# First full raw-Bass kernel for the two-layer graph recommender: embedding gather, looped edge aggregation by one-hot matmul, dense layers, scores and log-softmax

A Trainium2 kernel in raw Bass, reviewed for correctness before it was run.

## The reference

~~~python
import numpy as np
import jax
import jax.numpy as jnp
def _softmax(x, axis=-1):
    return jax.nn.softmax(x, axis=axis)
def _gelu(x):
    return jax.nn.gelu(x, approximate=True)
def _silu(x):
    return jax.nn.silu(x)
def _sigmoid(x):
    return jax.nn.sigmoid(x)
def _layernorm(x, axis=-1, eps=1e-05):
    m = jnp.mean(x, axis=axis, keepdims=True)
    v = jnp.var(x, axis=axis, keepdims=True)
    return (x - m) / jnp.sqrt(v + eps)
def _scatter_add(tgt, idx, src, axis=0):
    return tgt.at[idx].add(src)
def _segment_sum(src, seg, n):
    return jax.ops.segment_sum(src, seg, n)
kernel_name = 'mk_rec_standalone_d1_rec_r8_3b5bcd'
def setup_inputs(seed: int=0):
    np.random.seed(seed)
    _w = jnp.asarray
    def _rec_inputs():
        import jax
        import jax.numpy as jnp
        _rk = jax.random.key(seed)
        r_user_indices = jax.random.randint(jax.random.fold_in(_rk, 1), (2048,), 0, 1000, jnp.int32)
        return r_user_indices
    r_user_indices = _rec_inputs()
    def _L0_rec_setup():
        import jax, jax.numpy as jnp
        import numpy as np
        U, I, D, L, NNZ = (1000, 2000, 64, 2, 96000)
        N = U + I
        key = jax.random.key(seed)
        ks = jax.random.split(key, 10)
        return {'user_indices': jnp.arange(U, dtype=jnp.int64) if jax.config.jax_enable_x64 else jnp.arange(U, dtype=jnp.int32), 'item_indices': jnp.arange(I, dtype=jnp.int32), 'adj_rows': jax.random.randint(ks[0], (NNZ,), 0, N, dtype=jnp.int32), 'adj_cols': jax.random.randint(ks[1], (NNZ,), 0, N, dtype=jnp.int32), 'adj_vals': jax.random.uniform(ks[2], (NNZ,), dtype=jnp.float32), 'user_emb': 0.1 * jax.random.normal(ks[3], (U, D), dtype=jnp.float32), 'item_emb': 0.1 * jax.random.normal(ks[4], (I, D), dtype=jnp.float32), 'gc_W': 0.05 * jax.random.normal(ks[5], (L, D, D), dtype=jnp.float32), 'gc_b': jnp.zeros((L, D), dtype=jnp.float32), 'bi_W': 0.05 * jax.random.normal(ks[6], (L, D, D), dtype=jnp.float32), 'bi_b': jnp.zeros((L, D), dtype=jnp.float32)}
    _L0_rec_all = _L0_rec_setup()
    _L0_rec_in = {k: v for k, v in _L0_rec_all.items() if k in ('item_indices', 'adj_rows', 'adj_cols', 'adj_vals', 'user_emb', 'item_emb', 'gc_W', 'gc_b', 'bi_W', 'bi_b')}
    del _L0_rec_all
    return {'r_user_indices': r_user_indices, 'L0_rec_item_indices': _L0_rec_in['item_indices'], 'L0_rec_adj_rows': _L0_rec_in['adj_rows'], 'L0_rec_adj_cols': _L0_rec_in['adj_cols'], 'L0_rec_adj_vals': _L0_rec_in['adj_vals'], 'L0_rec_user_emb': _L0_rec_in['user_emb'], 'L0_rec_item_emb': _L0_rec_in['item_emb'], 'L0_rec_gc_W': _L0_rec_in['gc_W'], 'L0_rec_gc_b': _L0_rec_in['gc_b'], 'L0_rec_bi_W': _L0_rec_in['bi_W'], 'L0_rec_bi_b': _L0_rec_in['bi_b']}
def reference(r_user_indices, L0_rec_item_indices, L0_rec_adj_rows, L0_rec_adj_cols, L0_rec_adj_vals, L0_rec_user_emb, L0_rec_item_emb, L0_rec_gc_W, L0_rec_gc_b, L0_rec_bi_W, L0_rec_bi_b):
    import jax
    import jax.numpy as jnp
    def _L0_rec_ref(user_indices, item_indices, adj_rows, adj_cols, adj_vals, user_emb, item_emb, gc_W, gc_b, bi_W, bi_b):
        import jax, jax.numpy as jnp
        import numpy as np
        U, I, D, L, NNZ = (1000, 2000, 64, 2, 96000)
        N = U + I
        ego = jnp.concatenate([user_emb[user_indices], item_emb[item_indices]], axis=0)
        n_nodes = ego.shape[0]
        all_embeddings = [ego]
        n_layers = gc_W.shape[0]
        for l in range(n_layers):
            side = jax.ops.segment_sum(adj_vals[:, None] * ego[adj_cols], adj_rows, num_segments=n_nodes)
            sum_emb = jax.nn.leaky_relu(side @ gc_W[l].T + gc_b[l], negative_slope=0.01)
            bi_emb = jax.nn.leaky_relu(ego * side @ bi_W[l].T + bi_b[l], negative_slope=0.01)
            ego = sum_emb + bi_emb
            all_embeddings.append(ego)
        all_emb = jnp.concatenate(all_embeddings, axis=1)
        n_users = user_indices.shape[0]
        u_g = all_emb[:n_users]
        i_g = all_emb[n_users:]
        scores = u_g @ i_g.T
        return jax.nn.log_softmax(scores, axis=1)
    y = _L0_rec_ref(r_user_indices, L0_rec_item_indices, L0_rec_adj_rows, L0_rec_adj_cols, L0_rec_adj_vals, L0_rec_user_emb, L0_rec_item_emb, L0_rec_gc_W, L0_rec_gc_b, L0_rec_bi_W, L0_rec_bi_b)
    return y
_drawn_inputs = setup_inputs
def setup_inputs(seed=0):
    import zlib
    import numpy as np
    out = dict(_drawn_inputs(seed))
    spreads = {'L0_rec_gc_b': (0.0, 0.1), 'L0_rec_bi_b': (0.0, 0.1)}
    factors = {}
    for name, (base, spread) in spreads.items():
        noise = np.random.default_rng([zlib.crc32(name.encode()), seed]).standard_normal(out[name].shape)
        drawn = base * np.exp(spread * noise) if base else spread * noise
        out[name] = jnp.asarray(drawn.astype(out[name].dtype))
    for name, factor in factors.items():
        out[name] = (out[name] * factor).astype(out[name].dtype)
    return out
~~~

## The kernel

A first version; none has passed the check yet.

The kernel gathers user and item embeddings into a feature-major layout and a node-major DRAM table. For each of the two layers it loops over 750 tiles of 128 edges: it gathers source rows by index, scales them by the edge value, and accumulates the segment sum in all eight PSUM banks with a one-hot matmul. A block-diagonal weight applies both dense branches in one matmul, and a stacked identity adds their leaky-ReLU halves. Scores are then formed per 128 users from the three concatenated embeddings, and log-softmax is taken straight out of PSUM with double-buffered stores.

~~~python
from contextlib import ExitStack
import concourse.bass as bass
from concourse import mybir
ALU = mybir.AluOpType
ACT = mybir.ActivationFunctionType
AX = mybir.AxisListType
F32 = mybir.dt.float32
BF16 = mybir.dt.bfloat16
I32 = mybir.dt.int32
U32 = mybir.dt.uint32
P = 128
NODE_TILE = 125
BANK = 512
CHUNK = 500
def build(nc, user_idx, item_idx, adj_rows, adj_cols, adj_vals, user_emb, item_emb,
          gc_W, gc_b, bi_W, bi_b, out):
    NU = user_idx.shape[0]
    NI = item_idx.shape[0]
    D = user_emb.shape[1]
    L = gc_W.shape[0]
    N = NU + NI
    UT = NU // P
    IT = -(-NI // P)
    GT = UT + IT
    LAST = NI - (IT - 1) * P
    NT = -(-N // NODE_TILE)
    NCOL = NT * NODE_TILE
    EDGES = adj_rows.shape[0]
    ET = EDGES // P
    CH = [(a, min(CHUNK, NCOL - a)) for a in range(0, NCOL, CHUNK)]
    NCH = len(CH)
    TPC = CHUNK // NODE_TILE
    WIDE = 8 * BANK
    assert N <= WIDE and EDGES % P == 0 and 2 * D == P and L == 2
    with ExitStack() as ctx:
        def sb(name, shape, dt=F32):
            return ctx.enter_context(nc.sbuf_tensor(name, shape, dt))
        def sem(name):
            return ctx.enter_context(nc.semaphore(name))
        ps = ctx.enter_context(nc.psum_tensor("ps", [P, 8, BANK], F32))
        table = nc.dram_tensor("ego_table", [NCOL, D], F32, kind="Internal").ap()
        idx = sb("idx", [P, GT], I32)
        ident = sb("ident", [P, P])
        fold = sb("fold", [P, D])
        wblk = sb("wblk", [P, L, P])
        wT = sb("wT", [P, L, P])
        bias = sb("bias", [P, L])
        gath = sb("gath", [P, GT, D])
        emb01 = sb("emb01", [P, NCOL])
        emb2 = sb("emb2", [D, NCOL])
        ego_nm = sb("ego_nm", [P, NT, D])
        stack = sb("stack", [P, NCOL])
        zb = sb("zb", [P, 2, CHUNK])
        lk = sb("lk", [P, 2, CHUNK])
        rows_i = sb("rows_i", [P, ET], I32)
        cols_i = sb("cols_i", [P, ET], I32)
        rv = sb("rv", [P, ET, 2])
        s_col = sb("s_col", [P, 1], I32)
        s_rv = sb("s_rv", [P, 2])
        s_idx = sb("s_idx", [P, 1], I32)
        s_zero = sb("s_zero", [P, 1], I32)
        s_g = sb("s_g", [P, D])
        s_gv = sb("s_gv", [P, D])
        s_iota = sb("s_iota", [P, WIDE])
        s_oh = sb("s_oh", [P, WIDE])
        sc = sb("sc", [P, UT, 5])
        res = sb("res", [P, 2, NI])
        junk = sb("junk", [P, NI], BF16)
        idx_loaded = sem("idx_loaded")
        w_loaded = sem("w_loaded")
        edges_loaded = sem("edges_loaded")
        consts_ready = sem("consts_ready")
        zeroed = sem("zeroed")
        gathered = sem("gathered")
        tr_ready = sem("tr_ready")
        tr_copied = sem("tr_copied")
        rv_ready = sem("rv_ready")
        nm_ready = sem("nm_ready")
        nm_copied = sem("nm_copied")
        table_written = sem("table_written")
        s_staged = sem("s_staged")
        s_gathered = sem("s_gathered")
        s_scaled = sem("s_scaled")
        s_summed = sem("s_summed")
        side_ready = sem("side_ready")
        stack_ready = sem("stack_ready")
        z_ready = sem("z_ready")
        zb_ready = sem("zb_ready")
        lk_ready = sem("lk_ready")
        e_ready = sem("e_ready")
        e_copied = sem("e_copied")
        score_ready = sem("score_ready")
        max_ready = sem("max_ready")
        exp_ready = sem("exp_ready")
        ln_ready = sem("ln_ready")
        shift_ready = sem("shift_ready")
        res_ready = sem("res_ready")
        stored = [sem("stored0"), sem("stored1")]
        block = ctx.enter_context(nc.Block())
        TG = 4
        NTG = GT // TG
        NMG = -(-NT // 8)
        Q = 4
        QC = NI // Q
        @block.sync
        def _(sp):
            with nc.allow_non_contiguous_dma("indices across partitions"):
                sp.dma_start(idx[:, 0:UT], user_idx.rearrange("(t p) -> p t", p=P)).then_inc(idx_loaded, 16)
                sp.dma_start(idx[:, UT:GT - 1], item_idx[0:(IT - 1) * P].rearrange("(t p) -> p t", p=P)).then_inc(idx_loaded, 16)
                sp.dma_start(idx[0:LAST, GT - 1:GT], item_idx[(IT - 1) * P:NI].rearrange("(p a) -> p a", a=1)).then_inc(idx_loaded, 16)
            sp.dma_start(rows_i[:, :], adj_rows.rearrange("(p t) -> p t", p=P)).then_inc(edges_loaded, 16)
            sp.dma_start(cols_i[:, :], adj_cols.rearrange("(p t) -> p t", p=P)).then_inc(edges_loaded, 16)
            with nc.allow_non_contiguous_dma("values next to rows"):
                sp.dma_start(rv[:, :, 1], adj_vals.rearrange("(p t) -> p t", p=P)).then_inc(edges_loaded, 16)
            sp.wait_ge(zeroed, 1)
            for l in range(L):
                sp.dma_start(wblk[0:D, l, 0:D], gc_W[l]).then_inc(w_loaded, 16)
                sp.dma_start(wblk[D:P, l, D:P], bi_W[l]).then_inc(w_loaded, 16)
                sp.dma_start(bias[0:D, l:l + 1], gc_b[l].rearrange("(p a) -> p a", a=1)).then_inc(w_loaded, 16)
                sp.dma_start(bias[D:P, l:l + 1], bi_b[l].rearrange("(p a) -> p a", a=1)).then_inc(w_loaded, 16)
            for l in range(L):
                sp.wait_ge(nm_copied, NMG)
                if l:
                    sp.wait_ge(e_copied, NCH)
                sp.dma_start(table.rearrange("(t p) d -> p t d", p=NODE_TILE), ego_nm[0:NODE_TILE, :, :]).then_inc(table_written, 16)
            for ut in range(UT):
                sp.wait_ge(res_ready, ut + 1)
                sp.dma_start(out[ut * P:(ut + 1) * P, :], res[:, ut % 2, :]).then_inc(stored[ut % 2], 16)
            for s in range(2):
                sp.wait_ge(stored[s], 16 * (UT // 2))
        @block.gpsimd
        def _(pool):
            nc.gpsimd.memset(ident[:, :], 0.0).then_inc(consts_ready, 1)
            nc.gpsimd.memset(fold[:, :], 0.0).then_inc(consts_ready, 1)
            nc.gpsimd.memset(wblk[:, :, :], 0.0).then_inc(zeroed, 1)
            nc.gpsimd.memset(s_zero[:, :], 0)
            pool.wait_ge(consts_ready, 2)
            nc.gpsimd.affine_select(out=ident[:, :], in_=ident[:, :], compare_op=ALU.not_equal, fill=1.0,
                                    base=0, pattern=[[-1, P]], channel_multiplier=1).then_inc(consts_ready, 1)
            nc.gpsimd.affine_select(out=fold[:, :], in_=fold[:, :], compare_op=ALU.not_equal, fill=1.0,
                                    base=0, pattern=[[-1, D]], channel_multiplier=1).then_inc(consts_ready, 1)
            pool.wait_ge(consts_ready, 4)
            nc.gpsimd.affine_select(out=fold[:, :], in_=fold[:, :], compare_op=ALU.not_equal, fill=1.0,
                                    base=-D, pattern=[[-1, D]], channel_multiplier=1).then_inc(consts_ready, 1)
            nc.gpsimd.iota(s_iota[:, :], pattern=[[1, WIDE]], base=0, channel_multiplier=0,
                           allow_small_or_imprecise_dtypes=True).then_inc(consts_ready, 1)
            pool.wait_ge(idx_loaded, 48)
            for t in range(GT):
                n = LAST if t == GT - 1 else P
                src = user_emb if t < UT else item_emb
                nc.gpsimd.indirect_dma_start(
                    gath[0:n, t, :], None, src,
                    bass.IndirectOffsetOnAxis(ap=idx[0:n, t:t + 1].bitcast(U32), axis=0)).then_inc(gathered, 16)
            for l in range(L):
                pool.wait_ge(table_written, 16 * (l + 1))
                with pool.Fori(0, ET) as t:
                    pool.wait_ge(s_staged, t + (l * ET + 1))
                    nc.gpsimd.tensor_tensor(s_idx[:, :], s_col[:, :], s_zero[:, :], ALU.add)
                    nc.gpsimd.drain()
                    nc.gpsimd.indirect_dma_start(
                        s_g[:, :], None, table,
                        bass.IndirectOffsetOnAxis(ap=s_idx[:, :].bitcast(U32), axis=0)).then_inc(s_gathered, 16)
        @block.tensor
        def _(pe):
            pe.wait_ge(consts_ready, 5)
            pe.wait_ge(gathered, 16 * GT)
            for g in range(NTG):
                for i in range(TG):
                    t = g * TG + i
                    n = LAST if t == GT - 1 else P
                    mm = nc.tensor.transpose(ps[0:D, g, i * P:i * P + n], gath[0:n, t, :], ident[0:n, 0:n])
                mm.then_inc(tr_ready, 1)
            pe.wait_ge(w_loaded, 16 * 4 * L)
            for l in range(L):
                pe.wait_ge(tr_copied, l + 1)
                nc.tensor.transpose(ps[:, l, 0:P], wblk[:, l, :], ident[:, :]).then_inc(tr_ready, 1)
            pe.wait_ge(tr_copied, NTG + L)
            for g in range(NMG):
                for i in range(min(8, NT - g * 8)):
                    a = (g * 8 + i) * NODE_TILE
                    mm = nc.tensor.transpose(ps[0:NODE_TILE, g, i * D:(i + 1) * D], emb01[0:D, a:a + NODE_TILE], ident[0:D, 0:D])
                mm.then_inc(nm_ready, 1)
            for l in range(L):
                def sum_tile(first):
                    for b in range(8):
                        mm = nc.tensor.matmul(ps[0:D, b, :], s_gv[:, :], s_oh[:, b * BANK:(b + 1) * BANK],
                                              start=first, stop=True, skip_group_check=True)
                    mm.then_inc(s_summed, 1)
                pe.wait_ge(nm_copied, NMG)
                if l:
                    pe.wait_ge(e_copied, NCH)
                pe.wait_ge(s_scaled, l * ET + 1)
                sum_tile(True)
                with pe.Fori(1, ET) as t:
                    pe.wait_ge(s_scaled, t + (l * ET + 1))
                    sum_tile(False)
                pe.wait_ge(side_ready, l + 1)
                for k, (a, w) in enumerate(CH):
                    n = l * NCH + k
                    pe.wait_ge(stack_ready, n + 1)
                    if n >= 2:
                        pe.wait_ge(zb_ready, n - 1)
                    nc.tensor.matmul(ps[:, k % 2, 0:w], wT[:, l, :], stack[:, a:a + w], start=True, stop=True).then_inc(z_ready, 1)
                    pe.wait_ge(lk_ready, n + 1)
                    if n >= 2:
                        pe.wait_ge(e_copied, n - 1)
                    mm = nc.tensor.matmul(ps[0:D, 2 + k % 2, 0:w], fold[:, :], lk[:, k % 2, 0:w], start=True, stop=True)
                    if l == 0:
                        for i in range(w // NODE_TILE):
                            mm = nc.tensor.matmul(ps[0:NODE_TILE, 4 + k % 2, i * D:(i + 1) * D], lk[:, k % 2, i * NODE_TILE:(i + 1) * NODE_TILE],
                                                  fold[:, :], start=True, stop=True)
                    mm.then_inc(e_ready, 1)
            pe.wait_ge(e_copied, L * NCH)
            for ut in range(UT):
                if ut >= 2:
                    pe.wait_ge(res_ready, ut - 1)
                for q in range(Q):
                    o = ps[:, (ut % 2) * Q + q, 0:QC]
                    u = slice(ut * P, (ut + 1) * P)
                    i = slice(NU + q * QC, NU + (q + 1) * QC)
                    nc.tensor.matmul(o, emb01[:, u], emb01[:, i], start=True, stop=False)
                    mm = nc.tensor.matmul(o, emb2[:, u], emb2[:, i], start=False, stop=True)
                mm.then_inc(score_ready, 1)
        @block.vector
        def _(dve):
            nc.vector.memset(emb01[0:D, N:NCOL], 0.0)
            for g in range(NTG):
                dve.wait_ge(tr_ready, g + 1)
                w = min(TG * P, N - g * TG * P)
                nc.vector.tensor_copy(emb01[0:D, g * TG * P:g * TG * P + w], ps[0:D, g, 0:w]).then_inc(tr_copied, 1)
            for l in range(L):
                dve.wait_ge(tr_ready, NTG + l + 1)
                nc.vector.tensor_copy(wT[:, l, :], ps[:, l, 0:P]).then_inc(tr_copied, 1)
            for g in range(NMG):
                dve.wait_ge(nm_ready, g + 1)
                n = min(8, NT - g * 8)
                nc.vector.tensor_copy(ego_nm[0:NODE_TILE, g * 8:g * 8 + n, :],
                                      ps[0:NODE_TILE, g, 0:n * D].rearrange("p (t d) -> p t d", d=D)).then_inc(nm_copied, 1)
            dve.wait_ge(edges_loaded, 48)
            nc.vector.tensor_copy(rv[:, :, 0], rows_i[:, :]).then_inc(rv_ready, 1)
            dve.wait_ge(rv_ready, 1)
            dve.wait_ge(consts_ready, 6)
            for l in range(L):
                def stage(t, base):
                    if base is not None:
                        dve.wait_ge(s_summed, base)
                    nc.vector.tensor_copy(s_col[:, :], cols_i[:, bass.ds(t, 1)])
                    nc.vector.tensor_copy(s_rv[:, :], rv[:, bass.ds(t, 1), :].rearrange("p a b -> p (a b)")).then_inc(s_staged, 1)
                def scale(n):
                    dve.wait_ge(s_staged, n)
                    nc.vector.tensor_scalar(s_oh[:, :], s_iota[:, :], s_rv[:, 0:1], None, ALU.is_equal)
                    dve.wait_ge(s_gathered, n * 16)
                    nc.vector.tensor_scalar(s_gv[:, :], s_g[:, :], s_rv[:, 1:2], None, ALU.mult).then_inc(s_scaled, 1)
                stage(0, l * ET if l else None)
                scale(l * ET + 1)
                with dve.Fori(1, ET) as t:
                    stage(t, t + l * ET)
                    scale(t + (l * ET + 1))
                dve.wait_ge(s_summed, (l + 1) * ET)
                nc.vector.memset(stack[0:D, N:NCOL], 0.0)
                nc.vector.tensor_copy(stack[0:D, 0:N], ps[0:D, :, :].rearrange("p b c -> p (b c)")[:, 0:N]).then_inc(side_ready, 1)
                dve.wait_ge(side_ready, l + 1)
                ego = emb01 if l == 0 else emb2
                def mult(k):
                    a, w = CH[k]
                    nc.vector.tensor_tensor(stack[D:P, a:a + w], ego[0:D, a:a + w], stack[0:D, a:a + w], ALU.mult).then_inc(stack_ready, 1)
                mult(0)
                for k, (a, w) in enumerate(CH):
                    n = l * NCH + k
                    if k + 1 < NCH:
                        mult(k + 1)
                    dve.wait_ge(zb_ready, n + 1)
                    if n >= 2:
                        dve.wait_ge(e_ready, n - 1)
                    nc.vector.scalar_tensor_tensor(out=lk[:, k % 2, 0:w], in0=zb[:, k % 2, 0:w], scalar=0.01, in1=zb[:, k % 2, 0:w],
                                                   op0=ALU.mult, op1=ALU.max).then_inc(lk_ready, 1)
                    dve.wait_ge(e_ready, n + 1)
                    if l == 0:
                        nc.vector.tensor_copy(emb01[D:P, a:a + w], ps[0:D, 2 + k % 2, 0:w])
                        t0, nt = a // NODE_TILE, w // NODE_TILE
                        nc.vector.tensor_copy(ego_nm[0:NODE_TILE, t0:t0 + nt, :],
                                              ps[0:NODE_TILE, 4 + k % 2, 0:nt * D].rearrange("p (t d) -> p t d", d=D))
                    nc.vector.tensor_copy(emb2[:, a:a + w], ps[0:D, 2 + k % 2, 0:w]).then_inc(e_copied, 1)
            def row_max(ut):
                dve.wait_ge(score_ready, ut + 1)
                nc.vector.tensor_reduce(sc[:, ut, 0:1], ps[:, ut % 2 * Q:ut % 2 * Q + Q, 0:QC], AX.XY, ALU.max).then_inc(max_ready, 1)
                dve.wait_ge(max_ready, 2 * ut + 1)
                nc.vector.tensor_scalar(sc[:, ut, 1:2], sc[:, ut, 0:1], -1.0, None, ALU.mult).then_inc(max_ready, 1)
            def subtract(ut):
                dve.wait_ge(ln_ready, ut + 1)
                nc.vector.tensor_tensor(sc[:, ut, 4:5], sc[:, ut, 0:1], sc[:, ut, 3:4], ALU.add).then_inc(shift_ready, 1)
                dve.wait_ge(shift_ready, ut + 1)
                if ut >= 2:
                    dve.wait_ge(stored[ut % 2], 16 * (ut // 2))
                nc.vector.tensor_scalar(res[:, ut % 2, :].rearrange("p (q c) -> p q c", q=Q), ps[:, ut % 2 * Q:ut % 2 * Q + Q, 0:QC],
                                        sc[:, ut, 4:5], None, ALU.subtract).then_inc(res_ready, 1)
            for ut in range(UT):
                row_max(ut)
                if ut:
                    subtract(ut - 1)
            subtract(UT - 1)
        @block.scalar
        def _(act):
            for l in range(L):
                for k, (a, w) in enumerate(CH):
                    n = l * NCH + k
                    act.wait_ge(z_ready, n + 1)
                    if n >= 2:
                        act.wait_ge(lk_ready, n - 1)
                    nc.scalar.activation(zb[:, k % 2, 0:w], ps[:, k % 2, 0:w], ACT.Identity, bias=bias[:, l:l + 1]).then_inc(zb_ready, 1)
            for ut in range(UT):
                act.wait_ge(max_ready, 2 * ut + 2)
                if ut:
                    act.wait_ge(exp_ready, ut)
                nc.scalar.activation(junk[:, :].rearrange("p (q c) -> p q c", q=Q), ps[:, ut % 2 * Q:ut % 2 * Q + Q, 0:QC], ACT.Exp,
                                     bias=sc[:, ut, 1:2], accum_out=sc[:, ut, 2:3]).then_inc(exp_ready, 1)
                act.wait_ge(exp_ready, ut + 1)
                nc.scalar.activation(sc[:, ut, 3:4], sc[:, ut, 2:3], ACT.Ln).then_inc(ln_ready, 1)
_INS = ["r_user_indices", "L0_rec_item_indices", "L0_rec_adj_rows", "L0_rec_adj_cols", "L0_rec_adj_vals",
        "L0_rec_user_emb", "L0_rec_item_emb", "L0_rec_gc_W", "L0_rec_gc_b", "L0_rec_bi_W", "L0_rec_bi_b"]
def kernel(**inputs):
    import numpy as np
    import concourse.bacc as bacc
    from concourse.bass_utils import run_bass_kernel_spmd
    nc = bacc.Bacc("TRN2", target_bir_lowering=False, num_devices=1)
    arrays, args = {}, []
    for name in _INS:
        a = np.ascontiguousarray(inputs[name])
        arrays[f"in_{name}"] = a
        args.append(nc.dram_tensor(f"in_{name}", a.shape, mybir.dt.from_np(a.dtype), kind="ExternalInput").ap())
    shape = (inputs["r_user_indices"].shape[0], inputs["L0_rec_item_indices"].shape[0])
    args.append(nc.dram_tensor("out_scores", shape, F32, kind="ExternalOutput").ap())
    build(nc, *args)
    r = run_bass_kernel_spmd(nc, [arrays], core_ids=[0])
    return r.results[0]["out_scores"]
~~~

## The check

The check is the build for the chip, then a run in the instruction-level simulator with its race detector on. The run must end, and the outputs must be finite and agree with the reference within bounds. The ways it can end:

A. it passes
B. a data race: two accesses to the same memory (SBUF, PSUM or DRAM) that nothing orders, a PSUM bank conflict among them
C. a semaphore race: a wait that different increments can meet, or an increment or clear that is not ordered with a wait and can change what the wait sees
D. deadlock or hang: instructions wait on each other for ever, whether the build finds the cycle, the simulator stops, or the run times out
E. NaN or inf turns up in an output or on the way
F. wrong values: finite, but they differ from the reference by more than the check allows
G. a read of memory that was never written or still holds another tile's data, or an access out of bounds
H. the build refuses the kernel: no space, an operand or instruction that the hardware rules do not allow, or a check of the builder such as low-precision accumulation
I. the chip stops the program with an error

## The review, before the run

Sizes: N=4048, NT=33, NCOL=4125, NCH=9 (last chunk 125 wide), GT=32, LAST=80, ET=750. SBUF comes to about 140 KiB per partition and PSUM is exactly eight banks, so space is fine.

**Edge loop, highest risk.** The staging buffers are single, so every trip must be serial.
- Vector waits `s_summed` ≥ t + l·750, writes `s_col` and `s_rv`, and raises `s_staged`.
- Pool waits `t + (l*ET+1)`, copies to `s_idx`, drains, and issues the gather.
- Vector waits `n * 16` on `s_gathered` and raises `s_scaled`. PE sums and raises `s_summed`.
- Overwrites of `s_col`, `s_idx`, `s_g`, `s_gv` and `s_oh` all sit behind this chain. Layer 1 starts at 751 on each side, and the largest count is 24000.
- Only one gather is in flight, so no partial DMA count can satisfy a wait.

The place that deserves least trust is `nc.gpsimd.drain()`. It alone orders the Pool write of `s_idx` before the indirect DMA that reads it. It also carries the Pool read of `s_col` into the later chain. The Trainium skill's PSUM page says a drain waits for the engine to go fully idle, so this should hold.

**Same-engine reads after writes.** `s_rv`, `rv`, `stack`, `sc` and the `fold` selects each have a wait on the engine's own semaphore. `s_zero` has no increment, but `consts_ready` ≥ 4 comes from later Pool instructions. `s_oh` and `s_col` rely on in-order completion before the next increment.

**PSUM.**
- Gather transposes fill banks 0–7. Weight transposes reuse bank l after `tr_copied` ≥ l+1. Node-major transposes wait for 10.
- Sums wait for `nm_copied` ≥ 5, and in layer 1 also `e_copied` ≥ 9. The z matmuls wait for `side_ready`.
- Each sum bank gets one start per layer over all 512 columns, then accumulates. Packed 64-column outputs in banks 4/5 do not accumulate, so cleared bits are harmless.

**Chunk parity.** NCH is odd and buffers use `k % 2`, so n=8 and n=9 both use slot 0 while the waits say n−1. The layer boundary closes this: PE waits `e_copied` ≥ 9, Vector has already waited `e_ready` ≥ 9, and ACT waits `z_ready` ≥ 10.

**Table and embeddings.** The table rewrite waits for `e_copied` ≥ 9, after every layer-0 gather. `ego_nm` is overwritten only after `table_written` reached Pool, and so Vector through `s_gathered`. In layer 1, `mult(k)` reads `emb2` before its chunk is replaced.

**Softmax.** Score banks alternate in halves. PE at ut waits `res_ready` ≥ ut−1. Max, exp and subtract on one half are chained by `max_ready` and `ln_ready`. `stored[ut % 2]` ≥ 16·(ut//2) protects `res`. `row_max(2)` follows `subtract(0)`, so there is no cycle.

**Other counts.** `idx_loaded` 48, `edges_loaded` 48, `w_loaded` 128 and `gathered` 512 are each waited at their full totals.

**Initialisation and bounds.** Padding columns of `emb01` and `stack` are zeroed, the off-diagonal of `wblk` is zeroed before its loads, and all 4125 table rows are written. Node indices stay below 3000. Partition shifts 0→64 start on quadrant boundaries, and paired SBUF inputs start together.

**Numerics.** The block weight transpose gives W·side. `max(0.01z, z)` is the leaky ReLU. `(ego*side) @ W.T` matches Python precedence. Only the discarded `junk` is bf16, and the exp sum goes to fp32.

**Build.** The strided `rv[:, :, 1]` load makes about 6000 descriptors per DMA engine, well under 65,535. Bias loads sit outside the non-contiguous allowance, but `gc_b[l]` and `bi_b[l]` are contiguous rows in DRAM, and the SBUF side is one element per partition. Builder signatures and register-valued waits remain a residual risk.

Chances: A 57%, B 12%, C 4%, D 6%, E 2%, F 4%, G 3%, H 11%, I 1%.

Forecast: A

## The result

The version passed the check.

## Why

The run settles that the build accepts the kernel, that it ends with no race reported, and that the outputs agree within bounds. No variant was run. The reasons below come from the code, and every broken variant is not run.

**Edge loop.** All staging buffers are single, so the ring of counts must serialise 750 trips per layer.
- Vector enters each trip but the first of layer 0 through `dve.wait_ge(s_summed, base)`. Pool follows on `pool.wait_ge(s_staged, t + (l*ET+1))`.
- Vector takes the gather on `dve.wait_ge(s_gathered, n * 16)`. PE takes the scaled tile on `pe.wait_ge(s_scaled, t + (l*ET+1))`.
- `s_summed` at the new count therefore implies that the previous trip's gather, scaling and matmuls are done. That frees `s_col`, `s_idx`, `s_g`, `s_gv` and `s_oh`.
- With one gather in flight, 16·n can only mean that gather n is complete.
- A Vector wait one lower would let `s_oh` be rewritten under the matmuls.

**Index copy.** `s_idx` gets no increment. Between its write and the gather stands only `nc.gpsimd.drain()`. The race detector reported nothing there. The outcome without that line is unknown.

**Same-engine dependences.** `dve.wait_ge(s_staged, n)` puts a semaphore between writing `s_rv` and reading it as a scalar. The Trainium skill's VectorE page says that program order alone can give a stale scalar.

Layer 1 reads `emb2` after layer 0 wrote it on the same engine. Vector's loop waits for `s_summed` ≥ 751, and PE reaches that only after `pe.wait_ge(e_copied, NCH)`.

**PSUM.** `sum_tile(True)` opens each of the eight banks once per layer over 512 columns, and later tiles accumulate. Opening with `start=True` on every trip would keep only the last tile.

The side copy waits for `(l + 1) * ET`. Layer 1 sums wait for nine `e_copied`, so no reader remains on banks 0 to 5.

**Odd chunk count.** Slots use `k % 2`, while waits count n = 9l + k. At n = 9, slot 0 was last used at n = 8, yet `pe.wait_ge(zb_ready, n - 1)` asks only for 8. PE had already waited for `e_copied` ≥ 9, ACT then needs `z_ready` ≥ 10, and Vector had already waited for `e_ready` ≥ 9. The layer-boundary `e_copied` waits are not the sole cover: `pe.wait_ge(side_ready, l + 1)` asks for a count that Vector raises for layer 1 after its last layer-0 chunk.

**Waits met indirectly.** ACT never waits on `w_loaded` for `bias`. It waits on `z_ready`, and PE passed `pe.wait_ge(w_loaded, 16 * 4 * L)` earlier.

PE asks for `consts_ready` 5 of 6. In Pool's program order the fifth increment is that of the last `fold` select, and the sixth is that of the iota, which PE never reads. Besides, PE first uses `fold` after `lk_ready`, and Vector passed `dve.wait_ge(consts_ready, 6)` long before.

**Softmax.** The halves alternate by `ut % 2`, and PE waits for `res_ready` ≥ ut − 1. `16 * (ut // 2)` on each `stored` semaphore keeps one store per slot in flight. Row-max subtraction bounds the exponent's argument at zero.

**Not settled.** The numerical margin is not shown. Nothing shows whether every wait is needed.

## On a chip

The least certain point on a chip is the Pool add into `s_idx` followed by a drain and an indirect DMA: the Trainium skill's GPSIMD page says that program order does not hold the eight cores back from one another, and asks for a wait on the producer's semaphore. That a drain covers those writes before descriptor generation reads them rests on the statement the review cites, that a drain waits for the engine to go fully idle, and on the simulator pass; no run on a chip has tested it. Hardware accuracy of `ACT.Exp` and `ACT.Ln`, and run time, are also not run.

## The review in hindsight

The forecast was right. The deciding step was following the single-buffered edge loop as one ring of counts, with offsets at 751 for layer 1. From that it concluded that "Only one gather is in flight, so no partial DMA count can satisfy a wait." The check at n = 8 and n = 9 was also worth its place. The local `n - 1` waits look too weak there, and the review found the layer-boundary waits that close the gap.

It named `nc.gpsimd.drain()` as the place to trust least and said why, which still stands as the weakest link.

There is one small gap. The readers of the constants on PE and of `bias` on ACT were not traced: PE waits for five of six `consts_ready` increments, the sixth being the iota that it never reads, and ACT reads `bias` with no wait of its own. Both are safe in the code, but the review closes neither with a line. Its 12 percent on a race partly covers such places.

## What to carry to other kernels

When a loop reuses single buffers across several engines, follow one trip around the full ring of semaphores and check that the last wait implies every earlier reader is done. Where slots go by a per-layer index and waits by a global one, work out the first trip after the boundary by hand, above all when the trip count is odd. For a read with no wait of its own, find the chain that covers it. On VectorE, check that a semaphore wait stands between writing a value and reading it as a scalar in the next instruction.
